# Reordering the sync queue's start-up loads and spreads, with the second lookup and the w2 load moved later

A Trainium2 kernel in raw Bass, reviewed for correctness before it was run.

## The reference

~~~python
import numpy as np
import jax
import jax.numpy as jnp
def _softmax(x, axis=-1):
    return jax.nn.softmax(x, axis=axis)
def _gelu(x):
    return jax.nn.gelu(x, approximate=True)
def _silu(x):
    return jax.nn.silu(x)
def _sigmoid(x):
    return jax.nn.sigmoid(x)
def _layernorm(x, axis=-1, eps=1e-05):
    m = jnp.mean(x, axis=axis, keepdims=True)
    v = jnp.var(x, axis=axis, keepdims=True)
    return (x - m) / jnp.sqrt(v + eps)
def _scatter_add(tgt, idx, src, axis=0):
    return tgt.at[idx].add(src)
def _segment_sum(src, seg, n):
    return jax.ops.segment_sum(src, seg, n)
kernel_name = 'mk_dlrm_tower_d1_rec_r8_eac613'
def setup_inputs(seed: int=0):
    np.random.seed(seed)
    _w = jnp.asarray
    def _rec_inputs():
        import jax
        import jax.numpy as jnp
        _tk = jax.random.key(seed)
        dense_ctx = jax.random.normal(jax.random.fold_in(_tk, 190), (512, 16), jnp.float32)
        ids = jnp.stack([jax.random.randint(jax.random.fold_in(_tk, 200 + f), (512,), 0, v, jnp.int32) for f, v in enumerate([1000, 1000, 1000, 1250, 12500, 1000, 1250, 125000, 12500, 1250, 1250, 1250, 1250, 12500, 1000, 125000, 125000, 1250, 1000, 1250, 12500, 12500, 12500, 1250, 1250, 1000, 12500, 1250, 1250, 1000, 1250, 1250])], axis=1)
        tbl_0 = 0.05 * jax.random.normal(jax.random.fold_in(_tk, 500 + 0), (1000, 64), jnp.float32)
        tbl_1 = 0.05 * jax.random.normal(jax.random.fold_in(_tk, 500 + 1), (1000, 64), jnp.float32)
        tbl_2 = 0.05 * jax.random.normal(jax.random.fold_in(_tk, 500 + 2), (1000, 64), jnp.float32)
        tbl_3 = 0.05 * jax.random.normal(jax.random.fold_in(_tk, 500 + 3), (1250, 64), jnp.float32)
        tbl_4 = 0.05 * jax.random.normal(jax.random.fold_in(_tk, 500 + 4), (12500, 64), jnp.float32)
        tbl_5 = 0.05 * jax.random.normal(jax.random.fold_in(_tk, 500 + 5), (1000, 64), jnp.float32)
        tbl_6 = 0.05 * jax.random.normal(jax.random.fold_in(_tk, 500 + 6), (1250, 64), jnp.float32)
        tbl_7 = 0.05 * jax.random.normal(jax.random.fold_in(_tk, 500 + 7), (125000, 64), jnp.float32)
        tbl_8 = 0.05 * jax.random.normal(jax.random.fold_in(_tk, 500 + 8), (12500, 64), jnp.float32)
        tbl_9 = 0.05 * jax.random.normal(jax.random.fold_in(_tk, 500 + 9), (1250, 64), jnp.float32)
        tbl_10 = 0.05 * jax.random.normal(jax.random.fold_in(_tk, 500 + 10), (1250, 64), jnp.float32)
        tbl_11 = 0.05 * jax.random.normal(jax.random.fold_in(_tk, 500 + 11), (1250, 64), jnp.float32)
        tbl_12 = 0.05 * jax.random.normal(jax.random.fold_in(_tk, 500 + 12), (1250, 64), jnp.float32)
        tbl_13 = 0.05 * jax.random.normal(jax.random.fold_in(_tk, 500 + 13), (12500, 64), jnp.float32)
        tbl_14 = 0.05 * jax.random.normal(jax.random.fold_in(_tk, 500 + 14), (1000, 64), jnp.float32)
        tbl_15 = 0.05 * jax.random.normal(jax.random.fold_in(_tk, 500 + 15), (125000, 64), jnp.float32)
        tbl_16 = 0.05 * jax.random.normal(jax.random.fold_in(_tk, 500 + 16), (125000, 64), jnp.float32)
        tbl_17 = 0.05 * jax.random.normal(jax.random.fold_in(_tk, 500 + 17), (1250, 64), jnp.float32)
        tbl_18 = 0.05 * jax.random.normal(jax.random.fold_in(_tk, 500 + 18), (1000, 64), jnp.float32)
        tbl_19 = 0.05 * jax.random.normal(jax.random.fold_in(_tk, 500 + 19), (1250, 64), jnp.float32)
        tbl_20 = 0.05 * jax.random.normal(jax.random.fold_in(_tk, 500 + 20), (12500, 64), jnp.float32)
        tbl_21 = 0.05 * jax.random.normal(jax.random.fold_in(_tk, 500 + 21), (12500, 64), jnp.float32)
        tbl_22 = 0.05 * jax.random.normal(jax.random.fold_in(_tk, 500 + 22), (12500, 64), jnp.float32)
        tbl_23 = 0.05 * jax.random.normal(jax.random.fold_in(_tk, 500 + 23), (1250, 64), jnp.float32)
        tbl_24 = 0.05 * jax.random.normal(jax.random.fold_in(_tk, 500 + 24), (1250, 64), jnp.float32)
        tbl_25 = 0.05 * jax.random.normal(jax.random.fold_in(_tk, 500 + 25), (1000, 64), jnp.float32)
        tbl_26 = 0.05 * jax.random.normal(jax.random.fold_in(_tk, 500 + 26), (12500, 64), jnp.float32)
        tbl_27 = 0.05 * jax.random.normal(jax.random.fold_in(_tk, 500 + 27), (1250, 64), jnp.float32)
        tbl_28 = 0.05 * jax.random.normal(jax.random.fold_in(_tk, 500 + 28), (1250, 64), jnp.float32)
        tbl_29 = 0.05 * jax.random.normal(jax.random.fold_in(_tk, 500 + 29), (1000, 64), jnp.float32)
        tbl_30 = 0.05 * jax.random.normal(jax.random.fold_in(_tk, 500 + 30), (1250, 64), jnp.float32)
        tbl_31 = 0.05 * jax.random.normal(jax.random.fold_in(_tk, 500 + 31), (1250, 64), jnp.float32)
        _rk = jax.random.fold_in(_tk, 7)
        W_top1 = 0.0606339 * jax.random.normal(jax.random.fold_in(_tk, 801), (272, 512), jnp.float32)
        W_top2 = 0.0441942 * jax.random.normal(jax.random.fold_in(_tk, 802), (512, 256), jnp.float32)
        W_top3 = 0.0625 * jax.random.normal(jax.random.fold_in(_tk, 803), (256, 1), jnp.float32)
        b_top1 = jnp.zeros((512,), jnp.float32)
        b_top2 = jnp.zeros((256,), jnp.float32)
        return (dense_ctx, ids, tbl_0, tbl_1, tbl_2, tbl_3, tbl_4, tbl_5, tbl_6, tbl_7, tbl_8, tbl_9, tbl_10, tbl_11, tbl_12, tbl_13, tbl_14, tbl_15, tbl_16, tbl_17, tbl_18, tbl_19, tbl_20, tbl_21, tbl_22, tbl_23, tbl_24, tbl_25, tbl_26, tbl_27, tbl_28, tbl_29, tbl_30, tbl_31, W_top1, b_top1, W_top2, b_top2, W_top3)
    dense_ctx, ids, tbl_0, tbl_1, tbl_2, tbl_3, tbl_4, tbl_5, tbl_6, tbl_7, tbl_8, tbl_9, tbl_10, tbl_11, tbl_12, tbl_13, tbl_14, tbl_15, tbl_16, tbl_17, tbl_18, tbl_19, tbl_20, tbl_21, tbl_22, tbl_23, tbl_24, tbl_25, tbl_26, tbl_27, tbl_28, tbl_29, tbl_30, tbl_31, W_top1, b_top1, W_top2, b_top2, W_top3 = _rec_inputs()
    def _L0_rec_setup():
        import jax, jax.numpy as jnp
        import numpy as np
        EMB_DIM = 64
        NUM_FIELDS = 32
        NUM_PAIRS = NUM_FIELDS * (NUM_FIELDS - 1) // 2
        D1 = 256
        BATCH = 256
        key = jax.random.key(seed)
        k1, k2, k3 = jax.random.split(key, 3)
        feat_emb = jax.random.normal(k1, (BATCH, NUM_FIELDS, EMB_DIM), dtype=jnp.float32)
        lim_k = float(np.sqrt(6.0 / (EMB_DIM + EMB_DIM)))
        kernel = jax.random.uniform(k2, (EMB_DIM, NUM_PAIRS, EMB_DIM), minval=-lim_k, maxval=lim_k, dtype=jnp.float32)
        lim_w = float(np.sqrt(6.0 / (NUM_PAIRS + D1)))
        W = jax.random.uniform(k3, (D1, NUM_PAIRS), minval=-lim_w, maxval=lim_w, dtype=jnp.float32)
        b = jnp.zeros((D1,), dtype=jnp.float32)
        return {'feat_emb': feat_emb, 'kernel': kernel, 'W': W, 'b': b}
    _L0_rec_all = _L0_rec_setup()
    _L0_rec_in = {k: v for k, v in _L0_rec_all.items() if k in ('kernel', 'W', 'b')}
    del _L0_rec_all
    return {'dense_ctx': dense_ctx, 'ids': ids, 'tbl_0': tbl_0, 'tbl_1': tbl_1, 'tbl_2': tbl_2, 'tbl_3': tbl_3, 'tbl_4': tbl_4, 'tbl_5': tbl_5, 'tbl_6': tbl_6, 'tbl_7': tbl_7, 'tbl_8': tbl_8, 'tbl_9': tbl_9, 'tbl_10': tbl_10, 'tbl_11': tbl_11, 'tbl_12': tbl_12, 'tbl_13': tbl_13, 'tbl_14': tbl_14, 'tbl_15': tbl_15, 'tbl_16': tbl_16, 'tbl_17': tbl_17, 'tbl_18': tbl_18, 'tbl_19': tbl_19, 'tbl_20': tbl_20, 'tbl_21': tbl_21, 'tbl_22': tbl_22, 'tbl_23': tbl_23, 'tbl_24': tbl_24, 'tbl_25': tbl_25, 'tbl_26': tbl_26, 'tbl_27': tbl_27, 'tbl_28': tbl_28, 'tbl_29': tbl_29, 'tbl_30': tbl_30, 'tbl_31': tbl_31, 'W_top1': W_top1, 'b_top1': b_top1, 'W_top2': W_top2, 'b_top2': b_top2, 'W_top3': W_top3, 'L0_rec_kernel': _L0_rec_in['kernel'], 'L0_rec_W': _L0_rec_in['W'], 'L0_rec_b': _L0_rec_in['b']}
def reference(dense_ctx, ids, tbl_0, tbl_1, tbl_2, tbl_3, tbl_4, tbl_5, tbl_6, tbl_7, tbl_8, tbl_9, tbl_10, tbl_11, tbl_12, tbl_13, tbl_14, tbl_15, tbl_16, tbl_17, tbl_18, tbl_19, tbl_20, tbl_21, tbl_22, tbl_23, tbl_24, tbl_25, tbl_26, tbl_27, tbl_28, tbl_29, tbl_30, tbl_31, W_top1, b_top1, W_top2, b_top2, W_top3, L0_rec_kernel, L0_rec_W, L0_rec_b):
    import jax
    import jax.numpy as jnp
    def _L0_rec_ref(feat_emb, kernel, W, b):
        import jax, jax.numpy as jnp
        import numpy as np
        EMB_DIM = 64
        NUM_FIELDS = 32
        NUM_PAIRS = NUM_FIELDS * (NUM_FIELDS - 1) // 2
        D1 = 256
        BATCH = 256
        num_fields = feat_emb.shape[1]
        rows, cols = np.triu_indices(num_fields, k=1)
        p = feat_emb[:, rows, :]
        q = feat_emb[:, cols, :]
        pij = jnp.einsum('bpe,dpe,bpd->bp', p, kernel, q)
        return pij @ W.T + b
    e = jnp.stack([tbl_0[ids[:, 0]], tbl_1[ids[:, 1]], tbl_2[ids[:, 2]], tbl_3[ids[:, 3]], tbl_4[ids[:, 4]], tbl_5[ids[:, 5]], tbl_6[ids[:, 6]], tbl_7[ids[:, 7]], tbl_8[ids[:, 8]], tbl_9[ids[:, 9]], tbl_10[ids[:, 10]], tbl_11[ids[:, 11]], tbl_12[ids[:, 12]], tbl_13[ids[:, 13]], tbl_14[ids[:, 14]], tbl_15[ids[:, 15]], tbl_16[ids[:, 16]], tbl_17[ids[:, 17]], tbl_18[ids[:, 18]], tbl_19[ids[:, 19]], tbl_20[ids[:, 20]], tbl_21[ids[:, 21]], tbl_22[ids[:, 22]], tbl_23[ids[:, 23]], tbl_24[ids[:, 24]], tbl_25[ids[:, 25]], tbl_26[ids[:, 26]], tbl_27[ids[:, 27]], tbl_28[ids[:, 28]], tbl_29[ids[:, 29]], tbl_30[ids[:, 30]], tbl_31[ids[:, 31]]], axis=1)
    z = _L0_rec_ref(e, L0_rec_kernel, L0_rec_W, L0_rec_b)
    z = z.reshape(z.shape[0], -1)
    h = jnp.concatenate([z, dense_ctx], axis=1)
    h = jnp.maximum(h @ W_top1 + b_top1, 0.0)
    h = jnp.maximum(h @ W_top2 + b_top2, 0.0)
    y = h @ W_top3
    return y
_drawn_inputs = setup_inputs
def setup_inputs(seed=0):
    import zlib
    import numpy as np
    out = dict(_drawn_inputs(seed))
    spreads = {'b_top1': (0.0, 0.1), 'b_top2': (0.0, 0.1), 'L0_rec_b': (0.0, 0.1)}
    factors = {'tbl_0': 3.37,
     'tbl_1': 3.376,
     'tbl_2': 3.261,
     'tbl_3': 3.295,
     'tbl_4': 3.389,
     'tbl_5': 3.449,
     'tbl_6': 3.074,
     'tbl_7': 3.337,
     'tbl_8': 3.372,
     'tbl_9': 3.153,
     'tbl_10': 3.337,
     'tbl_11': 3.409,
     'tbl_12': 3.138,
     'tbl_13': 3.322,
     'tbl_14': 3.433,
     'tbl_15': 3.421,
     'tbl_16': 3.602,
     'tbl_17': 3.23,
     'tbl_18': 3.199,
     'tbl_19': 2.995,
     'tbl_20': 3.051,
     'tbl_21': 3.463,
     'tbl_22': 3.704,
     'tbl_23': 2.921,
     'tbl_24': 3.386,
     'tbl_25': 3.027,
     'tbl_26': 3.465,
     'tbl_27': 3.439,
     'tbl_28': 3.572,
     'tbl_29': 3.501,
     'tbl_30': 3.194,
     'tbl_31': 3.471}
    for name, (base, spread) in spreads.items():
        noise = np.random.default_rng([zlib.crc32(name.encode()), seed]).standard_normal(out[name].shape)
        drawn = base * np.exp(spread * noise) if base else spread * noise
        out[name] = jnp.asarray(drawn.astype(out[name].dtype))
    for name, factor in factors.items():
        out[name] = (out[name] * factor).astype(out[name].dtype)
    return out
~~~

## The kernel before

This version passed the check below.

~~~python
from contextlib import ExitStack
import numpy as np
import concourse.bass as bass
from concourse import mybir
F32 = mybir.dt.float32
F32R = mybir.dt.float32r
I32 = mybir.dt.int32
U32 = mybir.dt.uint32
ALU = mybir.AluOpType
ACT = mybir.ActivationFunctionType
P = 128
BATCH = 512
BT = BATCH // P
FIELDS = 32
D = 64
COUPLES = FIELDS // 2
PAIRS = FIELDS * (FIELDS - 1) // 2
D1 = 256
DENSE = 16
H1 = 512
H2 = 256
GROUPS = COUPLES * (COUPLES - 1) // 2
GROUP_COLS = 4 * D
CHUNK_GROUPS = 8
CHUNK_COLS = CHUNK_GROUPS * GROUP_COLS
HALF_COLS = CHUNK_COLS // 2
GROUP_CHUNKS = GROUPS // CHUNK_GROUPS
DIAG = GROUP_CHUNKS
ORDER = (0, 2, 3, 4, 1) + tuple(range(5, COUPLES))
LOOKUP_PLACES = (0, 4)
LOOKED_UP = len(LOOKUP_PLACES)
LOOKUP_ROWS = (1000, 1000, 1000, 1250)
LOOKUP_PARTS = 125
LOOKUP_MAX = max(LOOKUP_ROWS) // LOOKUP_PARTS
T_SLOTS = 3
PROD_SLOTS = 4
Q_SLOTS = 3
S_SLOTS = 2
R_SLOTS = 3
ONEHOT_SLOTS = 8
RAW_SLOTS = 3
HI_SLOTS = 2
STRIP = 32
FILL_TILES = 64
FILLS = 4
def make_plan():
    steps, first = [], {}
    for n in range(COUPLES):
        first[n] = len(steps)
        block = [("group", m, n) for m in range(n)]
        if n % 2:
            block.insert(1 if n == 1 else 0, ("diag", n - 1, n))
        steps += block
    group_step = [k for k, s in enumerate(steps) if s[0] == "group"]
    last_use = {}
    for k, (kind, m, n) in enumerate(steps):
        last_use[n] = k
        if kind == "diag":
            last_use[m] = k
    couples_at = {k: [] for k in range(len(steps))}
    late_couples_at = {k: [] for k in range(len(steps))}
    for n in range(COUPLES):
        at = 0 if n < 3 else 2 if n < 5 else first[n] - (6 if n < 8 else 8 if n == 8 else 10)
        couples_at[at].append(n)
        late_couples_at[at + (1 if n > 7 else 0)].append(n)
    order = [0, DIAG] + list(range(1, GROUP_CHUNKS))
    chunks_at = {k: [] for k in range(len(steps))}
    late_chunks_at = {k: [] for k in range(len(steps))}
    for c in order:
        at = 0 if c in (0, DIAG) else max(group_step[c * CHUNK_GROUPS] - (11 if c < R_SLOTS else 14), 1)
        chunks_at[at].append(c)
        late_chunks_at[at + 3 if at else 0].append(c)
    return steps, group_step, last_use, couples_at, late_couples_at, chunks_at, late_chunks_at, order
(STEPS, GROUP_STEP, LAST_USE, COUPLES_AT, LATE_COUPLES_AT, CHUNKS_AT, LATE_CHUNKS_AT,
 CHUNK_ORDER) = make_plan()
N_STEPS = len(STEPS)
BATCHES = N_STEPS // 2
FILL_BATCHES = FILL_TILES // 4
LAG = 3
def lookup_rows():
    part = np.arange(LOOKUP_PARTS)[:, None]
    return np.concatenate([part * (v // LOOKUP_PARTS) + np.arange(v // LOOKUP_PARTS)
                           for v in LOOKUP_ROWS], axis=1).astype(np.float32)
def fields_of(place):
    return 2 * ORDER[place], 2 * ORDER[place] + 1
def pair_index(i, j):
    i, j = min(i, j), max(i, j)
    return i * FIELDS - i * (i + 1) // 2 + j - i - 1
def chunk_pairs():
    return [(i, j) for kind, m, n in STEPS if kind == "group" for j in fields_of(n) for i in fields_of(m)]
def diag_pairs():
    return [pair_index(*fields_of(m)) for m in range(COUPLES)]
def slot_pairs():
    rows = [PAIRS] * (FILLS * P)
    for k, (kind, m, n) in enumerate(STEPS):
        for jj in range(2):
            tile = 2 * k + jj
            row = tile // FILL_TILES * P + STRIP * (tile % 4) + 2 * (tile % FILL_TILES // 4)
            if kind == "group":
                for half in range(2):
                    rows[row + half] = pair_index(fields_of(m)[half], fields_of(n)[jj])
            else:
                rows[row] = pair_index(*fields_of((m, n)[jj]))
    return rows
def build(nc, ids, ids_t, row_numbers, tables, k_chunks, w_slots, b_pair, w1, b1, w2, b2, w3, dense_t, out):
    with ExitStack() as ctx:
        def sb(name, shape, dt=F32):
            return ctx.enter_context(nc.sbuf_tensor(name, shape, dt))
        def sem(name):
            return ctx.enter_context(nc.semaphore(name))
        ids_sb = sb("ids_sb", [P, FIELDS, BT], I32)
        emb = sb("emb", [P, BT, FIELDS * D])
        et = sb("et", [P, COUPLES, BATCH])
        split = sb("split", [P, S_SLOTS, 2, BATCH], F32R)
        q = sb("q", [P, Q_SLOTS, 2, 2, BATCH], F32R)
        raw = sb("raw", [P, RAW_SLOTS, HALF_COLS])
        khi = sb("khi", [P, HI_SLOTS, HALF_COLS], F32R)
        r = sb("r", [P, R_SLOTS, CHUNK_COLS], F32R)
        rdiag = sb("rdiag", [P, CHUNK_COLS], F32R)
        row_of = sb("row_of", [LOOKUP_PARTS, sum(LOOKUP_ROWS) // LOOKUP_PARTS])
        prod = sb("prod", [P, PROD_SLOTS, 2, BATCH])
        pij = sb("pij", [P, FILLS, BATCH])
        ident = sb("ident", [P, P])
        sel = sb("sel", [P, 2 * STRIP - 2])
        w_sb = sb("w_sb", [P, 2, FILLS * P])
        bp_sb = sb("bp_sb", [P, 2])
        w1_sb = sb("w1_sb", [P, 2, H1])
        w1d_sb = sb("w1d_sb", [DENSE, H1])
        b1_sb = sb("b1_sb", [P, H1 // P])
        w2_sb = sb("w2_sb", [P, H1 // P, H2])
        b2_sb = sb("b2_sb", [P, H2 // P])
        w3_sb = sb("w3_sb", [P, H2 // P])
        dense_sb = sb("dense_sb", [DENSE, BATCH])
        wc = sb("wc", [P, FILLS, H1])
        bc = sb("bc", [P, H1 // P])
        y_sb = sb("y_sb", [1, BATCH])
        tbl = emb[0:LOOKUP_PARTS, :, (FIELDS - LOOKUP_MAX) * D:]
        onehot = et[0:LOOKUP_PARTS, COUPLES - ONEHOT_SLOTS:, :]
        ids_all = pij[0:LOOKUP_PARTS, :, :].bitcast(I32)
        h1 = emb[:, 0, :].rearrange("p (m b) -> p m b", b=BATCH)
        h2 = emb[:, 1, 0:2 * BATCH].rearrange("p (m b) -> p m b", b=BATCH)
        ps = ctx.enter_context(nc.psum_tensor("ps", [P, 8, BATCH], F32))
        def t_tile(k):
            s = k % T_SLOTS
            return ps[:, 2 * s:2 * s + 2, :]
        ACC, TP = 6, 7
        COUPLE_BANK = [ACC if n in LOOKUP_PLACES else TP for n in range(COUPLES)]
        H1_BANK = (4, 5, 0, 1)
        H2_BANK = (2, 3)
        ids_loaded = sem("ids_loaded")
        weights_loaded = sem("weights_loaded")
        mlp_loaded = sem("mlp_loaded")
        gathered = [sem(f"gathered{c}") for c in range(COUPLES)]
        raw_loaded = [sem(f"raw_loaded{s}") for s in range(RAW_SLOTS)]
        r_spread = [sem(f"r_spread{s}") for s in range(R_SLOTS)]
        diag_spread = sem("diag_spread")
        q_spread = [sem(f"q_spread{s}") for s in range(Q_SLOTS)]
        lookup_loaded = [sem(f"lookup_loaded{m}") for m in range(LOOKED_UP)]
        onehot_ready = sem("onehot_ready")
        onehot_used = sem("onehot_used")
        consts_zeroed = sem("consts_zeroed")
        ident_ready = sem("ident_ready")
        sel_ready = sem("sel_ready")
        wc_summed = sem("wc_summed")
        wc_ready = sem("wc_ready")
        bc_summed = sem("bc_summed")
        bc_ready = sem("bc_ready")
        transposed = sem("transposed")
        et_ready = sem("et_ready")
        q_hi_ready = sem("q_hi_ready")
        q_lo_ready = sem("q_lo_ready")
        k_hi_ready = sem("k_hi_ready")
        k_lo_ready = sem("k_lo_ready")
        t_ready = sem("t_ready")
        prod_ready = sem("prod_ready")
        pairs_summed = sem("pairs_summed")
        pij_ready = sem("pij_ready")
        h1_summed = sem("h1_summed")
        h1_ready = [sem(f"h1_ready{m}") for m in range(H1 // P)]
        h2_summed = sem("h2_summed")
        h2_ready = [sem(f"h2_ready{m}") for m in range(H2 // P)]
        y_summed = sem("y_summed")
        y_ready = sem("y_ready")
        stored = sem("stored")
        place = {c: s for s, c in enumerate(CHUNK_ORDER)}
        def wait_chunk_spread(eng, c):
            if c == DIAG:
                eng.wait_ge(diag_spread, 64)
            else:
                eng.wait_ge(r_spread[c % R_SLOTS], 64 * (c // R_SLOTS + 1))
        def wait_q_spread(eng, n):
            eng.wait_ge(q_spread[n % Q_SLOTS], 64 * (n // Q_SLOTS + 1))
        def lookup_blocks(m):
            blocks = [v // LOOKUP_PARTS for v in LOOKUP_ROWS]
            return [(f, c, sum(blocks[:f]) + c) for c in range(LOOKUP_MAX) for f in (2 * m, 2 * m + 1)
                    if c < blocks[f]]
        lookup_order = [x for m in range(LOOKED_UP) for x in lookup_blocks(m)]
        block = ctx.enter_context(nc.Block())
        @block.sync
        def _(sp):
            def load_chunk(s):
                if s >= RAW_SLOTS:
                    wait_chunk_spread(sp, CHUNK_ORDER[s - RAW_SLOTS])
                sp.dma_start(raw[:, s % RAW_SLOTS, :], k_chunks[CHUNK_ORDER[s]]).then_inc(
                    raw_loaded[s % RAW_SLOTS], 16)
            def spread_chunk(c):
                s = place[c]
                sp.wait_ge(k_lo_ready, s + 1)
                if c != DIAG and c >= R_SLOTS:
                    sp.wait_ge(t_ready, GROUP_STEP[(c - R_SLOTS + 1) * CHUNK_GROUPS - 1] + 1)
                dst = rdiag[:, :] if c == DIAG else r[:, c % R_SLOTS, :]
                done = diag_spread if c == DIAG else r_spread[c % R_SLOTS]
                for row, src in ((0, khi[:, s % HI_SLOTS, :].bitcast(F32)), (D, raw[:, s % RAW_SLOTS, :])):
                    for half in range(2):
                        sp.dma_start(dst[row:row + D, half * HALF_COLS:(half + 1) * HALF_COLS].bitcast(F32),
                                     src[half * D:(half + 1) * D, :]).then_inc(done, 16)
            def spread_couple(n):
                sp.wait_ge(q_lo_ready, n + 1)
                if n >= Q_SLOTS:
                    sp.wait_ge(t_ready, LAST_USE[n - Q_SLOTS] + 1)
                for field in range(2):
                    for half in range(2):
                        sp.dma_start(
                            q[half * D:(half + 1) * D, n % Q_SLOTS, field, :, :].bitcast(F32),
                            split[field * D:(field + 1) * D, n % S_SLOTS, :, :].bitcast(F32),
                        ).then_inc(q_spread[n % Q_SLOTS], 16)
            sp.dma_start(ids_sb[:, :, :], ids).then_inc(ids_loaded, 16)
            for m in range(LOOKED_UP):
                sp.dma_start(ids_all[:, 2 * m:2 * m + 2, :],
                             ids_t[2 * m:2 * m + 2, :].unsqueeze(0).broadcast_to([LOOKUP_PARTS, 2, BATCH])
                             ).then_inc(lookup_loaded[m], 16)
                if m == 0:
                    sp.dma_start(row_of[:, :], row_numbers).then_inc(lookup_loaded[m], 16)
                for f in (2 * m, 2 * m + 1):
                    sp.dma_start(tbl[:, f, 0:LOOKUP_ROWS[f] // LOOKUP_PARTS * D],
                                 tables[f].rearrange("(p c) d -> p (c d)", p=LOOKUP_PARTS)
                                 ).then_inc(lookup_loaded[m], 16)
            for s in range(2):
                load_chunk(s)
            sp.dma_start(w_sb[:, :, :], w_slots).then_inc(weights_loaded, 16)
            sp.dma_start(w1_sb[:, :, :], w1[0:D1, :].rearrange("(o p) m -> p o m", p=P)).then_inc(weights_loaded, 16)
            sp.dma_start(bp_sb[:, :], b_pair).then_inc(weights_loaded, 16)
            sp.dma_start(b1_sb[:, :], b1).then_inc(weights_loaded, 16)
            load_chunk(2)
            sp.dma_start(w1d_sb[:, :], w1[D1:D1 + DENSE, :]).then_inc(mlp_loaded, 16)
            sp.dma_start(dense_sb[:, :], dense_t).then_inc(mlp_loaded, 16)
            sp.dma_start(w2_sb[:, :, :], w2.rearrange("(k p) m -> p k m", p=P)).then_inc(mlp_loaded, 16)
            sp.dma_start(b2_sb[:, :], b2).then_inc(mlp_loaded, 16)
            sp.dma_start(w3_sb[:, :], w3).then_inc(mlp_loaded, 16)
            spread_chunk(CHUNK_ORDER[0])
            spread_couple(0)
            spread_couple(1)
            spread_chunk(DIAG)
            for k in range(N_STEPS):
                for n in LATE_COUPLES_AT[k]:
                    if n >= 2:
                        spread_couple(n)
                for c in LATE_CHUNKS_AT[k]:
                    if k:
                        spread_chunk(c)
                    s = place[c] - 1 + RAW_SLOTS
                    if RAW_SLOTS <= s < len(CHUNK_ORDER):
                        load_chunk(s)
            sp.wait_ge(y_ready, 1)
            sp.dma_start(out.rearrange("b o -> o b"), y_sb[:, :]).then_inc(stored, 16)
            sp.wait_ge(stored, 16)
        @block.gpsimd
        def _(pool):
            nc.gpsimd.memset(ident[:, :], 0.0).then_inc(consts_zeroed, 1)
            pool.wait_ge(consts_zeroed, 1)
            nc.gpsimd.affine_select(out=ident[:, :], in_=ident[:, :], compare_op=ALU.not_equal, fill=1.0,
                                    base=0, pattern=[[-1, P]], channel_multiplier=1).then_inc(ident_ready, 1)
            pool.wait_ge(ids_loaded, 16)
            for f in range(2 * LOOKED_UP, FIELDS):
                if f == FIELDS - LOOKUP_MAX:
                    pool.wait_ge(onehot_used, len(lookup_order))
                for bt in range(BT):
                    pool.indirect_dma_start(
                        emb[:, bt, f * D:(f + 1) * D], None, tables[f],
                        bass.IndirectOffsetOnAxis(ids_sb[:, f, bt:bt + 1].bitcast(U32), 0),
                    ).then_inc(gathered[f // 2], 16)
        @block.scalar
        def _(act):
            def chunk_hi(c):
                s = place[c]
                act.wait_ge(raw_loaded[s % RAW_SLOTS], 16 * (s // RAW_SLOTS + 1))
                if s >= HI_SLOTS:
                    wait_chunk_spread(act, CHUNK_ORDER[s - HI_SLOTS])
                nc.scalar.activation(khi[:, s % HI_SLOTS, :], raw[:, s % RAW_SLOTS, :],
                                     ACT.Copy).then_inc(k_hi_ready, 1)
            def couple_hi(n):
                looked_up = sum(x <= n for x in LOOKUP_PLACES)
                if n in LOOKUP_PLACES:
                    act.wait_ge(onehot_used, sum(len(lookup_blocks(m)) for m in range(looked_up)))
                else:
                    act.wait_ge(transposed, n + 1 - looked_up)
                nc.scalar.activation(et[:, n, :], ps[:, COUPLE_BANK[n], :], ACT.Copy).then_inc(et_ready, 1)
                if n >= S_SLOTS:
                    wait_q_spread(act, n - S_SLOTS)
                nc.scalar.activation(split[:, n % S_SLOTS, 0, :], ps[:, COUPLE_BANK[n], :],
                                     ACT.Copy).then_inc(q_hi_ready, 1)
            def take_pairs(f):
                act.wait_ge(pairs_summed, FILL_BATCHES * (f + 1))
                nc.scalar.activation(pij[:, f, :], ps[:, ACC, :], ACT.Copy).then_inc(pij_ready, 1)
            for c in CHUNKS_AT[0]:
                chunk_hi(c)
            for k in range(N_STEPS):
                for n in COUPLES_AT[k]:
                    couple_hi(n)
                    if n == 1:
                        for f in range(FILLS):
                            act.wait_ge(wc_summed, f + 1)
                            nc.scalar.activation(wc[:, f, :], ps[:, f, :], ACT.Copy).then_inc(wc_ready, 1)
                for c in CHUNKS_AT[k]:
                    if k:
                        chunk_hi(c)
                b = (k - LAG) // 2
                if k % 2 and k > LAG and (b + 1) % FILL_BATCHES == 0:
                    take_pairs(b // FILL_BATCHES)
            take_pairs(FILLS - 1)
            act.wait_ge(bc_ready, 1)
            for m in range(0, H1 // P, 2):
                act.wait_ge(h1_summed, m + 1)
                nc.scalar.activation(h1[:, m, :], ps[:, H1_BANK[m], :], ACT.Relu,
                                     bias=bc[:, m:m + 1]).then_inc(h1_ready[m], 1)
            act.wait_ge(mlp_loaded, 80)
            act.wait_ge(h2_summed, 1)
            nc.scalar.activation(h2[:, 0, :], ps[:, H2_BANK[0], :], ACT.Relu,
                                 bias=b2_sb[:, 0:1]).then_inc(h2_ready[0], 1)
            act.wait_ge(y_summed, 1)
            nc.scalar.activation(y_sb[:, :], ps[0:1, TP, :], ACT.Copy).then_inc(y_ready, 1)
        @block.vector
        def _(dve):
            def chunk_lo(c):
                s = place[c]
                dve.wait_ge(k_hi_ready, s + 1)
                nc.vector.tensor_tensor(raw[:, s % RAW_SLOTS, :], raw[:, s % RAW_SLOTS, :],
                                        khi[:, s % HI_SLOTS, :].bitcast(F32),
                                        ALU.subtract).then_inc(k_lo_ready, 1)
            def couple_lo(n):
                dve.wait_ge(q_hi_ready, n + 1)
                nc.vector.tensor_tensor(split[:, n % S_SLOTS, 1, :], et[:, n, :],
                                        split[:, n % S_SLOTS, 0, :].bitcast(F32),
                                        ALU.subtract).then_inc(q_lo_ready, 1)
            def multiply(k):
                kind, m, n = STEPS[k]
                dve.wait_ge(t_ready, k + 1)
                if k >= PROD_SLOTS:
                    dve.wait_ge(pairs_summed, (k - PROD_SLOTS) // 2 + 1)
                p_i = et[:, m, :].unsqueeze(1).broadcast_to([P, 2, BATCH]) if kind == "group" else et[:, m:n + 1, :]
                nc.vector.tensor_tensor(prod[:, k % PROD_SLOTS, :, :], t_tile(k), p_i,
                                        ALU.mult).then_inc(prod_ready, 1)
            def make_onehots(start, end):
                for i in range(start, end):
                    f, c, row = lookup_order[i]
                    if i >= ONEHOT_SLOTS:
                        dve.wait_ge(onehot_used, i - ONEHOT_SLOTS + 1)
                    dve.wait_ge(lookup_loaded[f // 2], 64 if f < 2 else 48)
                    nc.vector.tensor_scalar(onehot[:, i % ONEHOT_SLOTS, :], ids_all[:, f, :],
                                            row_of[:, row:row + 1], None, ALU.is_equal).then_inc(onehot_ready, 1)
            nc.vector.memset(sel[:, :], 0.0).then_inc(sel_ready, 1)
            dve.wait_ge(sel_ready, 1)
            nc.vector.memset(sel[0:D, STRIP - 2:STRIP - 1], 1.0).then_inc(sel_ready, 1)
            nc.vector.memset(sel[D:P, STRIP - 1:STRIP], 1.0).then_inc(sel_ready, 1)
            first_lookups = len(lookup_blocks(0))
            make_onehots(0, first_lookups)
            chunk_lo(CHUNK_ORDER[0])
            couple_lo(0)
            couple_lo(1)
            chunk_lo(DIAG)
            make_onehots(first_lookups, first_lookups + ONEHOT_SLOTS)
            dve.wait_ge(bc_summed, 1)
            dve.wait_ge(weights_loaded, 64)
            nc.vector.tensor_tensor(bc[:, :], ps[:, 4, 0:H1 // P], b1_sb[:, :], ALU.add).then_inc(bc_ready, 1)
            for k in range(N_STEPS):
                if LOOKUP_PLACES[1] in COUPLES_AT[k]:
                    make_onehots(first_lookups + ONEHOT_SLOTS, len(lookup_order))
                for n in LATE_COUPLES_AT[k]:
                    if n >= 2:
                        couple_lo(n)
                for c in LATE_CHUNKS_AT[k]:
                    if k:
                        chunk_lo(c)
                multiply(k)
            for m in range(1, H1 // P, 2):
                dve.wait_ge(h1_summed, m + 1)
                dve.wait_ge(bc_ready, 1)
                nc.vector.tensor_scalar(h1[:, m, :], ps[:, H1_BANK[m], :], bc[:, m:m + 1], 0.0,
                                        ALU.add, ALU.max).then_inc(h1_ready[m], 1)
            dve.wait_ge(mlp_loaded, 80)
            dve.wait_ge(h2_summed, 2)
            nc.vector.tensor_scalar(h2[:, 1, :], ps[:, H2_BANK[1], :], b2_sb[:, 1:2], 0.0,
                                    ALU.add, ALU.max).then_inc(h2_ready[1], 1)
        @block.tensor
        def _(pe):
            def look_up(start, end):
                for i in range(start, end):
                    f, c, row = lookup_order[i]
                    m = f // 2
                    if m == 1:
                        pe.wait_ge(q_hi_ready, LOOKUP_PLACES[0] + 1)
                    pe.wait_ge(lookup_loaded[m], 64 if m == 0 else 48)
                    pe.wait_ge(onehot_ready, i + 1)
                    half = f % 2 * D
                    nc.tensor.matmul(ps[half:half + D, ACC, :], tbl[:, f, c * D:(c + 1) * D],
                                     onehot[:, i % ONEHOT_SLOTS, :], start=(c == 0),
                                     stop=(c == LOOKUP_ROWS[f] // LOOKUP_PARTS - 1)).then_inc(onehot_used, 1)
            def transpose_couple(n):
                c = ORDER[n]
                pe.wait_ge(gathered[c], 16 * 2 * BT)
                before = [x for x in range(n) if x not in LOOKUP_PLACES]
                if before:
                    pe.wait_ge(q_hi_ready, before[-1] + 1)
                for bt in range(BT):
                    last = nc.tensor.transpose(ps[:, TP, bt * P:(bt + 1) * P],
                                               emb[:, bt, 2 * c * D:2 * (c + 1) * D], ident[:, :])
                last.then_inc(transposed, 1)
            def contract(k):
                kind, m, n = STEPS[k]
                if kind == "group":
                    g = GROUP_STEP.index(k)
                    c = g // CHUNK_GROUPS
                    at = g % CHUNK_GROUPS * GROUP_COLS
                    weights = [r[:, c % R_SLOTS, at + jj * P:at + (jj + 1) * P] for jj in range(2)]
                    right = [q[:, n % Q_SLOTS, jj] for jj in range(2)]
                else:
                    c = DIAG
                    weights = [rdiag[:, x * P:(x + 1) * P] for x in (m, n)]
                    right = [q[:, x % Q_SLOTS, 1] for x in (m, n)]
                    wait_q_spread(pe, m)
                wait_chunk_spread(pe, c)
                wait_q_spread(pe, n)
                if k >= T_SLOTS:
                    pe.wait_ge(prod_ready, k - T_SLOTS + 1)
                for jj in range(2):
                    for part in range(2):
                        last = nc.tensor.matmul(t_tile(k)[:, jj, :], weights[jj], right[jj][:, part, :],
                                                start=(part == 0), stop=(part == 1))
                last.then_inc(t_ready, 1)
            def sum_pairs(b):
                pe.wait_ge(prod_ready, 2 * b + 2)
                at = b % FILL_BATCHES
                if b == 0:
                    pe.wait_ge(q_hi_ready, LOOKUP_PLACES[1] + 1)
                if b >= FILL_BATCHES and at == 0:
                    pe.wait_ge(pij_ready, b // FILL_BATCHES)
                for x in range(4):
                    k = 2 * b + x // 2
                    last = nc.tensor.matmul(ps[STRIP * x:STRIP * (x + 1), ACC, :],
                                            sel[:, STRIP - 2 - 2 * at:2 * STRIP - 2 - 2 * at],
                                            prod[:, k % PROD_SLOTS, x % 2, :],
                                            start=(at == 0), stop=(at == FILL_BATCHES - 1))
                last.then_inc(pairs_summed, 1)
            def fold_weights(f):
                for o in range(2):
                    last = nc.tensor.matmul(ps[:, f, :], w_sb[:, o, f * P:(f + 1) * P], w1_sb[:, o, :],
                                            start=(o == 0), stop=(o == 1))
                last.then_inc(wc_summed, 1)
            first_lookups = len(lookup_blocks(0))
            look_up(0, first_lookups)
            pe.wait_ge(ident_ready, 1)
            transpose_couple(1)
            pe.wait_ge(weights_loaded, 64)
            for m in range(H1 // P):
                for o in range(2):
                    last = nc.tensor.matmul(ps[:, 4, m:m + 1], w1_sb[:, o, m * P:(m + 1) * P], bp_sb[:, o:o + 1],
                                            start=(o == 0), stop=(o == 1))
            last.then_inc(bc_summed, 1)
            for f in range(FILLS):
                fold_weights(f)
            pe.wait_ge(sel_ready, 3)
            for k in range(N_STEPS):
                for n in COUPLES_AT[k]:
                    if n == LOOKUP_PLACES[1]:
                        look_up(first_lookups + ONEHOT_SLOTS, len(lookup_order))
                    elif n >= 2:
                        if n + 1 == LOOKUP_PLACES[1]:
                            look_up(first_lookups, first_lookups + ONEHOT_SLOTS)
                        transpose_couple(n)
                if k < 2:
                    pe.wait_ge(wc_ready, 2 * k + 2)
                if k == 2:
                    pe.wait_ge(bc_ready, 1)
                contract(k)
                if k % 2 and k >= LAG:
                    sum_pairs((k - LAG) // 2)
            def h1_early(m):
                nc.tensor.matmul(ps[:, H1_BANK[m], :], w1d_sb[:, m * P:(m + 1) * P], dense_sb[:, :],
                                 start=True, stop=False)
                for f in range(FILLS - 1):
                    nc.tensor.matmul(ps[:, H1_BANK[m], :], wc[:, f, m * P:(m + 1) * P], pij[:, f, :],
                                     start=False, stop=False)
            pe.wait_ge(mlp_loaded, 80)
            pe.wait_ge(pij_ready, FILLS - 1)
            pe.wait_ge(prod_ready, N_STEPS - 2)
            for m in (0, 1):
                h1_early(m)
            sum_pairs(BATCHES - 1)
            for m in (2, 3):
                h1_early(m)
            pe.wait_ge(pij_ready, FILLS)
            for m in range(H1 // P):
                nc.tensor.matmul(ps[:, H1_BANK[m], :], wc[:, FILLS - 1, m * P:(m + 1) * P], pij[:, FILLS - 1, :],
                                 start=False, stop=True).then_inc(h1_summed, 1)
            for kk in range(H1 // P):
                pe.wait_ge(h1_ready[kk], 1)
                for m in range(H2 // P):
                    mm = nc.tensor.matmul(ps[:, H2_BANK[m], :], w2_sb[:, kk, m * P:(m + 1) * P], h1[:, kk, :],
                                          start=(kk == 0), stop=(kk == H1 // P - 1))
                    if kk == H1 // P - 1:
                        mm.then_inc(h2_summed, 1)
            for kk in range(H2 // P):
                pe.wait_ge(h2_ready[kk], 1)
                mm = nc.tensor.matmul(ps[0:1, TP, :], w3_sb[:, kk:kk + 1], h2[:, kk, :],
                                      start=(kk == 0), stop=(kk == H2 // P - 1))
            mm.then_inc(y_summed, 1)
def kernel(**inputs):
    import numpy as _np
    import concourse.bacc as _bacc
    from concourse import mybir as _mybir
    from concourse.bass_utils import run_bass_kernel_spmd as _run
    a = {name: _np.asarray(x) for name, x in inputs.items()}
    k = a["L0_rec_kernel"]
    pairs = chunk_pairs()
    blocks = [k[:, pair_index(i, j), :] if i < j else k[:, pair_index(i, j), :].T for i, j in pairs]
    group_part = _np.stack(blocks, axis=1).reshape(D, GROUP_CHUNKS, 2, HALF_COLS)
    diag_part = _np.concatenate([k[:, _np.array(diag_pairs()), :], _np.zeros((D, COUPLES, D), k.dtype)], axis=2)
    k_chunks = _np.concatenate([group_part, diag_part.reshape(D, 1, 2, HALF_COLS)], axis=1)
    k_chunks = k_chunks.transpose(1, 2, 0, 3).reshape(GROUP_CHUNKS + 1, P, HALF_COLS)
    w = _np.concatenate([a["L0_rec_W"], _np.zeros((D1, 1), k.dtype)], axis=1)[:, _np.array(slot_pairs())]
    arrays = {
        "ids_t": a["ids"].T[:2 * LOOKED_UP],
        "row_numbers": lookup_rows(),
        "ids": a["ids"].reshape(BT, P, FIELDS).transpose(1, 2, 0),
        "k_chunks": k_chunks,
        "w_slots": w.reshape(2, P, FILLS * P).transpose(1, 0, 2),
        "b_pair": a["L0_rec_b"].reshape(2, P).T,
        "w1": a["W_top1"],
        "b1": a["b_top1"].reshape(H1 // P, P).T,
        "w2": a["W_top2"],
        "b2": a["b_top2"].reshape(H2 // P, P).T,
        "w3": a["W_top3"].reshape(H2 // P, P).T,
        "dense_t": a["dense_ctx"].T,
    }
    for f in range(FIELDS):
        arrays[f"tbl_{f}"] = a[f"tbl_{f}"]
    arrays = {f"in_{name}": _np.ascontiguousarray(x) for name, x in arrays.items()}
    nc = _bacc.Bacc("TRN2", target_bir_lowering=False, num_devices=1)
    dram = {name[3:]: nc.dram_tensor(name, x.shape, _mybir.dt.from_np(x.dtype), kind="ExternalInput").ap()
            for name, x in arrays.items()}
    out = nc.dram_tensor("out_0", (BATCH, 1), _mybir.dt.float32, kind="ExternalOutput").ap()
    tables = [dram.pop(f"tbl_{f}") for f in range(FIELDS)]
    build(nc, tables=tables, out=out, **dram)
    result = _run(nc, [arrays], core_ids=[0])
    return result.results[0]["out_0"]
~~~

## The change

The change reorders the DMAs that the sync engine issues at the start, so that the bytes needed first arrive first. The first lookup, the first kernel chunk and the weights counted on `weights_loaded` go out ahead of the rest. The second lookup's tables wait until the first gathered couple has landed, and chunks 1 and 2 are loaded between the first couple spreads. The large `w2` load moves to the middle of the main loop, where it should no longer compete with the start-up traffic.

~~~diff
--- before.py
+++ after.py
@@ -202,8 +202,18 @@
                 if s >= RAW_SLOTS:
                     wait_chunk_spread(sp, CHUNK_ORDER[s - RAW_SLOTS])
                 sp.dma_start(raw[:, s % RAW_SLOTS, :], k_chunks[CHUNK_ORDER[s]]).then_inc(
                     raw_loaded[s % RAW_SLOTS], 16)
+            def load_lookup(m):
+                sp.dma_start(ids_all[:, 2 * m:2 * m + 2, :],
+                             ids_t[2 * m:2 * m + 2, :].unsqueeze(0).broadcast_to([LOOKUP_PARTS, 2, BATCH])
+                             ).then_inc(lookup_loaded[m], 16)
+                if m == 0:
+                    sp.dma_start(row_of[:, :], row_numbers).then_inc(lookup_loaded[m], 16)
+                for f in (2 * m, 2 * m + 1):
+                    sp.dma_start(tbl[:, f, 0:LOOKUP_ROWS[f] // LOOKUP_PARTS * D],
+                                 tables[f].rearrange("(p c) d -> p (c d)", p=LOOKUP_PARTS)
+                                 ).then_inc(lookup_loaded[m], 16)
             def spread_chunk(c):
                 s = place[c]
                 sp.wait_ge(k_lo_ready, s + 1)
                 if c != DIAG and c >= R_SLOTS:
@@ -224,34 +234,26 @@
                             q[half * D:(half + 1) * D, n % Q_SLOTS, field, :, :].bitcast(F32),
                             split[field * D:(field + 1) * D, n % S_SLOTS, :, :].bitcast(F32),
                         ).then_inc(q_spread[n % Q_SLOTS], 16)
             sp.dma_start(ids_sb[:, :, :], ids).then_inc(ids_loaded, 16)
-            for m in range(LOOKED_UP):
-                sp.dma_start(ids_all[:, 2 * m:2 * m + 2, :],
-                             ids_t[2 * m:2 * m + 2, :].unsqueeze(0).broadcast_to([LOOKUP_PARTS, 2, BATCH])
-                             ).then_inc(lookup_loaded[m], 16)
-                if m == 0:
-                    sp.dma_start(row_of[:, :], row_numbers).then_inc(lookup_loaded[m], 16)
-                for f in (2 * m, 2 * m + 1):
-                    sp.dma_start(tbl[:, f, 0:LOOKUP_ROWS[f] // LOOKUP_PARTS * D],
-                                 tables[f].rearrange("(p c) d -> p (c d)", p=LOOKUP_PARTS)
-                                 ).then_inc(lookup_loaded[m], 16)
-            for s in range(2):
-                load_chunk(s)
-            sp.dma_start(w_sb[:, :, :], w_slots).then_inc(weights_loaded, 16)
+            load_lookup(0)
+            load_chunk(0)
             sp.dma_start(w1_sb[:, :, :], w1[0:D1, :].rearrange("(o p) m -> p o m", p=P)).then_inc(weights_loaded, 16)
             sp.dma_start(bp_sb[:, :], b_pair).then_inc(weights_loaded, 16)
             sp.dma_start(b1_sb[:, :], b1).then_inc(weights_loaded, 16)
+            sp.dma_start(w_sb[:, :, :], w_slots).then_inc(weights_loaded, 16)
+            spread_chunk(CHUNK_ORDER[0])
+            sp.wait_ge(gathered[ORDER[1]], 16 * 2 * BT)
+            load_lookup(1)
+            spread_couple(0)
+            load_chunk(1)
+            spread_couple(1)
             load_chunk(2)
+            spread_chunk(DIAG)
             sp.dma_start(w1d_sb[:, :], w1[D1:D1 + DENSE, :]).then_inc(mlp_loaded, 16)
             sp.dma_start(dense_sb[:, :], dense_t).then_inc(mlp_loaded, 16)
-            sp.dma_start(w2_sb[:, :, :], w2.rearrange("(k p) m -> p k m", p=P)).then_inc(mlp_loaded, 16)
             sp.dma_start(b2_sb[:, :], b2).then_inc(mlp_loaded, 16)
             sp.dma_start(w3_sb[:, :], w3).then_inc(mlp_loaded, 16)
-            spread_chunk(CHUNK_ORDER[0])
-            spread_couple(0)
-            spread_couple(1)
-            spread_chunk(DIAG)
             for k in range(N_STEPS):
                 for n in LATE_COUPLES_AT[k]:
                     if n >= 2:
                         spread_couple(n)
@@ -260,8 +262,10 @@
                         spread_chunk(c)
                     s = place[c] - 1 + RAW_SLOTS
                     if RAW_SLOTS <= s < len(CHUNK_ORDER):
                         load_chunk(s)
+                if k == N_STEPS // 2:
+                    sp.dma_start(w2_sb[:, :, :], w2.rearrange("(k p) m -> p k m", p=P)).then_inc(mlp_loaded, 16)
             sp.wait_ge(y_ready, 1)
             sp.dma_start(out.rearrange("b o -> o b"), y_sb[:, :]).then_inc(stored, 16)
             sp.wait_ge(stored, 16)
         @block.gpsimd
~~~

## The check

The check is the build for the chip, then a run in the instruction-level simulator with its race detector on. The run must end, and the outputs must be finite and agree with the reference within bounds. The ways it can end:

A. it passes
B. a data race: two accesses to the same memory (SBUF, PSUM or DRAM) that nothing orders, a PSUM bank conflict among them
C. a semaphore race: a wait that different increments can meet, or an increment or clear that is not ordered with a wait and can change what the wait sees
D. deadlock or hang: instructions wait on each other for ever, whether the build finds the cycle, the simulator stops, or the run times out
E. NaN or inf turns up in an output or on the way
F. wrong values: finite, but they differ from the reference by more than the check allows
G. a read of memory that was never written or still holds another tile's data, or an access out of bounds
H. the build refuses the kernel: no space, an operand or instruction that the hardware rules do not allow, or a check of the builder such as low-precision accumulation
I. the chip stops the program with an error

## The review, before the run

Only the sync stream changes. ACT, DVE, PE and Pool keep their old order, so the question is whether the new SP order still feeds their fixed sequences of waits. Per the Trainium skill's architecture page, each engine runs its own instruction stream and meets the others only through semaphores.

**Least trust: `load_chunk(1)` placed after `spread_couple(0)`.**

- SP: `spread_couple(0)` begins with `sp.wait_ge(q_lo_ready, n + 1)`, so it needs `q_lo_ready >= 1`. Only after that does SP issue `load_chunk(1)`, the first increment of `raw_loaded[1]`.
- DVE: the first `q_lo_ready` increment comes from `couple_lo(0)`, which waits for `q_hi_ready >= 1`.
- ACT: the first `q_hi_ready` increment comes from `couple_hi(0)`, inside `for k in range(N_STEPS)`. Ahead of that loop stands `for c in CHUNKS_AT[0]: chunk_hi(c)`.
- `make_plan` gives `at = 0 if c in (0, DIAG)` and at least 1 for every other chunk. With `order = [0, DIAG] + ...`, `CHUNKS_AT[0]` is `[0, DIAG]`.
- `chunk_hi(DIAG)` has `s = place[DIAG] = 1`, so it runs `act.wait_ge(raw_loaded[1], 16)`. That needs `load_chunk(1)`.

The cycle is closed: SP waits for DVE's `couple_lo(0)`, DVE waits for ACT's `couple_hi(0)`, ACT is held in `chunk_hi(DIAG)`, and that waits for a DMA which SP has not issued. No other instruction increments `raw_loaded[1]`. In the old order, `for s in range(2): load_chunk(s)` ran before any spread, so the wait was always met.

**Where each engine stops**

- SP gets past `spread_chunk(0)`, because `chunk_hi(0)` and `chunk_lo(0)` need only chunk 0. It gets past `gathered[ORDER[1]] >= 128` and issues `load_lookup(1)`. It stops at `q_lo_ready >= 1`.
- ACT stops at `raw_loaded[1] >= 16`.
- DVE does 16 one-hots and `chunk_lo(0)`, then stops at `q_hi_ready >= 1`.
- PE does 16 lookups, transposes couple 1, and computes the bias and the four weight folds. It stops in `transpose_couple(2)` at `q_hi_ready >= 2`.
- Pool gathers fields 4 to 21, then stops at `onehot_used >= 34` with 16 reached.

**Checked and safe**

- The wait on `gathered[2]`: fields 4 and 5, four gathers each, 16 per DMA, make 128. Pool issues these first and needs only `ids_loaded`, so this wait does not hang.
- `lookup_loaded`: 64 for m = 0 (ids, row numbers, two tables) and 48 for m = 1, as the waits expect.
- `weights_loaded`: four DMAs still make 64. Moving `w_sb` last changes nothing, since every reader waits for the full 64.
- `mlp_loaded`: five DMAs still make 80. `w2` goes out at k = 64 of 128 steps, before any wait for 80.
- `tbl` shares `emb` columns from field 22 on, and Pool waits for all 34 one-hots before writing there. `ids_all` aliases `pij`, with its first write after the lookups as before.
- Raw slots: chunks 0, 1 and 2 use distinct slots. From s = 3 on, `load_chunk` waits for the spread of chunk s - 3.
- The DMAs issued before the stop write disjoint areas, and their readers wait for full counts, so no race should be reported first.
- Shapes, dtypes and access patterns are the old ones, so the build has nothing new to refuse. Numerics do not change.

Chances: A 2%, B 1%, C 1%, D 94%, E 0.5%, F 0.5%, G 0.5%, H 0.5%, I 0%.

Forecast: D.

## The result

The version deadlocked.

~~~text
DeadlockException: Deadlock detected!
simulate(): machine quiescent with 27 timeline(s) still parked — deadlock:
  core 0 I-1400: parked on DeviceAcquire { device: Engine { engine: PE, component: WAIT_STAGE }, role: OTHER, parts: DeviceParts { mask: 65535, mode: 0 } }
  core 0 I-1400: parked on SemWait { wait: SyncWait { sync_type: semaphore, id: 142, ant_name: Some("q_hi_ready"), wait_mode: sem_ge_imm, wait_value: Some(2), wait_reg: None }, receive_overhead_ns: 29 }
  core 0 I-1401: parked on DeviceAcquire { device: Engine { engine: PE, component: WAIT_STAGE }, role: OTHER, parts: DeviceParts { mask: 65535, mode: 0 } }
  core 0 I-1402: parked on DeviceAcquire { device: Engine { engine: PE, component: WAIT_STAGE }, role: OTHER, parts: DeviceParts { mask: 65535, mode: 0 } }
  core 0 I-1403: parked on DeviceAcquire { device: Engine { engine: PE, component: WAIT_STAGE }, role: OTHER, parts: DeviceParts { mask: 65535, mode: 0 } }
  core 0 I-1406: parked on DeviceAcquire { device: Engine { engine: PE, component: WAIT_STAGE }, role: OTHER, parts: DeviceParts { mask: 65535, mode: 0 } }
  core 0 I-513: parked on SemWait { wait: SyncWait { sync_type: semaphore, id: 132, ant_name: Some("onehot_used"), wait_mode: sem_ge_imm, wait_value: Some(34), wait_reg: None }, receive_overhead_ns: 8 }
  core 0 I-637: parked on SemWait { wait: SyncWait { sync_type: semaphore, id: 120, ant_name: Some("raw_loaded1"), wait_mode: sem_ge_imm, wait_value: Some(16), wait_reg: None }, receive_overhead_ns: 8 }
  core 0 I-639: parked on DeviceAcquire { device: Engine { engine: Activation, component: WAIT_STAGE }, role: OTHER, parts: DeviceParts { mask: 65535, mode: 0 } }
  core 0 I-640: parked on DeviceAcquire { device: Engine { engine: Activation, component: WAIT_STAGE }, role: OTHER, parts: DeviceParts { mask: 65535, mode: 0 } }
  core 0 I-642: parked on DeviceAcquire { device: Engine { engine: Activation, component: WAIT_STAGE }, role: OTHER, parts: DeviceParts { mask: 65535, mode: 0 } }
  core 0 I-643: parked on DeviceAcquire { device: Engine { engine: Activation, component: WAIT_STAGE }, role: OTHER, parts: DeviceParts { mask: 65535, mode: 0 } }
  core 0 I-645: parked on DeviceAcquire { device: Engine { engine: Activation, component: WAIT_STAGE }, role: OTHER, parts: DeviceParts { mask: 65535, mode: 0 } }
  core 0 I-647: parked on DeviceAcquire { device: Engine { engine: Activation, component: WAIT_STAGE }, role: OTHER, parts: DeviceParts { mask: 65535, mode: 0 } }
[cut]
~~~

## The repair

A later version passed the same check. Against the failing version:

~~~diff
--- before.py
+++ after.py
@@ -243,9 +243,9 @@
             sp.dma_start(w_sb[:, :, :], w_slots).then_inc(weights_loaded, 16)
             spread_chunk(CHUNK_ORDER[0])
             sp.wait_ge(gathered[ORDER[1]], 16 * 2 * BT)
+            load_chunk(1)
             load_lookup(1)
             spread_couple(0)
-            load_chunk(1)
             spread_couple(1)
             load_chunk(2)
             spread_chunk(DIAG)
@@ -306,12 +306,12 @@
             def take_pairs(f):
                 act.wait_ge(pairs_summed, FILL_BATCHES * (f + 1))
                 nc.scalar.activation(pij[:, f, :], ps[:, ACC, :], ACT.Copy).then_inc(pij_ready, 1)
-            for c in CHUNKS_AT[0]:
-                chunk_hi(c)
+            chunk_hi(CHUNK_ORDER[0])
             for k in range(N_STEPS):
                 for n in COUPLES_AT[k]:
                     couple_hi(n)
                     if n == 1:
+                        chunk_hi(DIAG)
                         for f in range(FILLS):
                             act.wait_ge(wc_summed, f + 1)
                             nc.scalar.activation(wc[:, f, :], ps[:, f, :], ACT.Copy).then_inc(wc_ready, 1)
~~~

## Which parts matter

Each of these was run through the same check:

- only the part of the repair at lines 246 to 248 (from `load_lookup(1)`) of the failing version: passed the check
- only the part of the repair at lines 309 to 310 (from `for c in CHUNKS_AT[0]:`) of the failing version: read memory that it had not written, or went out of bounds ("RuntimeError: Attempt to read data for sbuf tensor khi (id: 12) accessed memory that's uninitialized")
- only the part of the repair at lines 315 to 315 (from `for f in range(FILLS):`) of the failing version: deadlocked, as before

## Why

**The fault.** One DMA was moved behind a wait that cannot be met until that DMA has landed.

On SP, the new order is `spread_couple(0)`, then `load_chunk(1)`. `spread_couple(0)` opens with `sp.wait_ge(q_lo_ready, n + 1)`, which here means `q_lo_ready >= 1`. `load_chunk(1)` is the first increment of `raw_loaded[1]`.

On ACT, `for c in CHUNKS_AT[0]:` stands before the step loop, and `couple_hi(0)` stands inside that loop. `make_plan` sets `at = 0 if c in (0, DIAG)` and at least 1 for every other chunk, so `CHUNKS_AT[0]` is `[0, DIAG]`. `place[DIAG]` is 1, so `chunk_hi(DIAG)` waits for `raw_loaded[1] >= 16`.

On DVE, `chunk_lo(CHUNK_ORDER[0])` comes after the first 16 one-hots. `couple_lo(0)` follows, waiting for `q_hi_ready >= 1` and then giving the first increment of `q_lo_ready`.

The ring is therefore:

- SP waits at `spread_couple(0)` for DVE's `couple_lo(0)`.
- DVE waits for ACT's `couple_hi(0)`.
- ACT has not reached `couple_hi(0)`, because it is held earlier, in `chunk_hi(DIAG)`.
- That wait needs `load_chunk(1)`, which stands after SP's own wait.

**The message.**

- ACT is the wait on `raw_loaded1` for 16, with later Activation instructions queued behind it.
- PE is `q_hi_ready` for 2. Only `transpose_couple(2)` asks PE for that value: `before` is `[1]`, so it waits for 1 + 1.
- The wait on `onehot_used` for 34 is Pool's, at `f == FIELDS - LOOKUP_MAX`. The blocks are 8 + 8 + 8 + 10 = 34, and only the first 16 can have run. PE's remaining look-ups come after its stop.

PE and Pool are victims, not members of the ring. The SP and DVE waits are not in the printed part of the list, so they are read from the code.

**The repair.** Moving `load_chunk(1)` ahead of `load_lookup(1)`, and so ahead of `spread_couple(0)`, passed the check alone. It is a cure: the load that ACT needs is now issued before SP can wait on anything that depends on ACT's later work. What still stands before it on SP needs only chunk 0, the first lookup and Pool's first gathers.

The ACT edits are not needed for the pass.

- Replacing the loop with `chunk_hi(CHUNK_ORDER[0])` alone removes the only call of `chunk_hi(DIAG)`, since inside the step loop `chunk_hi` runs only under `if k:`. It does open the ring. `GROUP_STEP[8]` is 10, so chunk 1 is due at `max(10 - 11, 1)` = 1. Its `chunk_hi` has place 2, writes `khi` slot 0 and raises `k_hi_ready` to 2. That count lets `chunk_lo(DIAG)` through to `khi` slot 1, which nobody has written. This is the uninitialised `khi` read that the run reported.
- Adding `chunk_hi(DIAG)` after `couple_hi(1)` alone leaves the early call in place, and the run deadlocked as before.

Together, these two edits move `chunk_hi(DIAG)` behind both first couples. By the trace that would also break the ring with the SP order left as it was (not run). The two are sound only as a pair.

**No part in the fault.** The moved `w_sb` and `w2` loads, the helper `load_lookup` and the wait on `gathered[ORDER[1]]` all remain in the passing version. Whether the ACT move gains time is not shown.

## On a chip

It would hang a chip as well: all five instruction streams (SP, ACT, DVE, PE and Pool) block on semaphores that nothing left running can raise, so this is no mere objection of the checker. This rests on the code and on the Trainium skill's page on debugging hangs, which names an unsatisfiable set of semaphore waits as a cause; a run on a chip is not shown.

## The review in hindsight

The review forecast D and named the exact ring.

The deciding step was not the SP diff itself. It was evaluating `make_plan` for engines that the diff does not touch: `CHUNKS_AT[0]` is `[0, DIAG]`, and `chunk_hi(DIAG)` has `s = place[DIAG] = 1`. The load is called `load_chunk(1)`, yet its index is a place in `CHUNK_ORDER`, so the data it brings is the DIAG chunk that ACT takes before any couple. Reading the 1 as chunk 1, which ACT takes only at step 1, would have hidden the cycle.

It also asked who else could raise `raw_loaded[1]` and wrote that no other instruction does. Strictly, later calls such as `load_chunk(4)` raise it too, but they stand behind SP's stop, so the conclusion holds. It predicted where the other engines would stop. The printed waits agree: `raw_loaded1` at 16, `q_hi_ready` at 2 and `onehot_used` at 34. The places it gave for SP and DVE lie outside the printed part of the message.

Of the items it listed as safe, the `gathered[2]` wait and the totals of 64, 48 and 80 are kept in the version that passed.

## What to carry to other kernels

When one engine's stream is reordered, list for each DMA moved past a wait who consumes it, and whether that consumer stands, in its own stream, before the work that the wait depends on. Evaluate the schedule tables and index maps with real values, because an argument such as `load_chunk(1)` may be a place in an order and not a chunk number. When a producer call is moved between two places, make both edits together: a counting semaphore can be satisfied by the next producer's increment, and the reader then takes a slot that was never written, as the run of the ACT removal alone showed.
